# A change to a kernel

A Trainium2 kernel in raw Bass. Each change is traced through the code before it is run; then its result is given, and at the end why.

## The inputs

From the reference program:

~~~python
kernel_name = 'mk_decoder_postln_d4_seqx_r8_6d6d22'
~~~

The reference program's inputs, by name, type and shape:

~~~text
x: float32 [4, 512, 128]
ctx_1024: float32 [4, 154, 128]
mask_BxS2_if1: int32 [4, 154]
mask_BxSxS2_ik0: int32 [4, 512, 154]
mask_BxS2_bk0: bool [4, 154]
L0_attn_Wq: float32 [128, 128]
L0_attn_Wk: float32 [128, 128]
L0_attn_Wv: float32 [128, 128]
L0_xattn_w_q: float32 [128, 128]
L0_xattn_w_k: float32 [128, 128]
L0_xattn_w_v: float32 [128, 128]
L0_xattn_w_o: float32 [128, 128]
L0_ffn_gate_weight: float32 [16, 128]
L0_ffn_e_bias: float32 [16]
L0_ffn_gate_proj: float32 [16, 64, 128]
L0_ffn_up_proj: float32 [16, 64, 128]
L0_ffn_down_proj: float32 [16, 128, 64]
L1_attn_q_proj_weight: float32 [128, 128]
L1_attn_k_proj_weight: float32 [128, 128]
L1_attn_v_proj_weight: float32 [128, 128]
L1_attn_o_proj_weight: float32 [128, 128]
L1_xattn_Wq: float32 [128, 128]
L1_xattn_Wkv: float32 [16, 128]
L1_xattn_Wc: float32 [128, 128]
L1_ffn_ln_g: float32 [128]
L1_ffn_ln_b: float32 [128]
L1_ffn_attn_w: float32 [128, 128]
L1_ffn_attn_b: float32 [128]
L1_ffn_gate_w: float32 [128, 8]
L1_ffn_w1: float32 [8, 128, 512]
L1_ffn_b1: float32 [8, 512]
L1_ffn_w2: float32 [8, 512, 128]
L1_ffn_b2: float32 [8, 128]
L1_ffn_next_w: float32 [128, 128]
L1_ffn_next_b: float32 [128]
L2_attn_wq1: float32 [16, 128, 8]
L2_attn_wk1: float32 [16, 128, 8]
L2_attn_wq2: float32 [16, 128, 8]
L2_attn_wk2: float32 [16, 128, 8]
L2_attn_wv: float32 [16, 128, 8]
L2_attn_ln_gamma: float32 [128]
L2_attn_ln_beta: float32 [128]
L2_attn_lamb: float32 []
L2_xattn_W_kv: float32 [128, 256]
L2_xattn_b_kv: float32 [256]
L2_xattn_W_q: float32 [128, 128]
L2_xattn_b_q: float32 [128]
L2_xattn_W_o: float32 [128, 128]
L2_xattn_b_o: float32 [128]
L2_ffn_gate_w: float32 [128, 64]
L2_ffn_shared_gate_w: float32 [128, 1]
L2_ffn_shared_gate_up_w: float32 [128, 512]
L2_ffn_shared_down_w: float32 [256, 128]
L2_ffn_expert_gate_up_w: float32 [64, 128, 128]
L2_ffn_expert_down_w: float32 [64, 64, 128]
L3_attn_Wqkv: float32 [384, 128]
L3_attn_bqkv: float32 [384]
L3_attn_Wproj: float32 [128, 128]
L3_attn_bproj: float32 [128]
L3_attn_scale: float32 []
L3_xattn_ln_x_g: float32 [128]
L3_xattn_ln_x_b: float32 [128]
L3_xattn_ln_l_g: float32 [128]
L3_xattn_ln_l_b: float32 [128]
L3_xattn_q_gamma: float32 [64]
L3_xattn_k_gamma: float32 [64]
L3_xattn_W_q: float32 [128, 128]
L3_xattn_W_kv: float32 [128, 256]
L3_xattn_W_out: float32 [128, 128]
L3_xattn_b_out: float32 [128]
L3_ffn_Wqkv: float32 [6, 128, 3072]
L3_ffn_q_scale: float32 [6, 64]
L3_ffn_k_scale: float32 [6, 64]
L3_ffn_Wo: float32 [6, 1024, 128]
L3_ffn_ln_g: float32 [6, 128]
L3_ffn_ln_b: float32 [6, 128]
L3_ffn_W1: float32 [6, 128, 682]
L3_ffn_b1: float32 [6, 682]
L3_ffn_W2: float32 [6, 341, 128]
L3_ffn_b2: float32 [6, 128]
~~~

## The kernel

This version passes the check below. Parts that the changes do not touch are left out, as marked.

~~~python
from contextlib import ExitStack
import concourse.bass as bass
from concourse import mybir
F32 = mybir.dt.float32
BF16 = mybir.dt.bfloat16
I32 = mybir.dt.int32
U32 = mybir.dt.uint32
ALU = mybir.AluOpType
ACT = mybir.ActivationFunctionType
AX = mybir.AxisListType
P = 128
B, S, D = 4, 512, 128
CTX = 154
T = B * S
QT = S // P
NT = T // P
WINDOW = 32
H, DH = 16, 8
PAIRS = H // 2
EPS = 1e-5
MASKED = -1e20
KT_CTX = ((0, P), (P, CTX - P))
KT_SELF = tuple((P * i, P) for i in range(QT))
STAGES = tuple(range(12))
Q_PIECES = (0, 0, 1, 1, 0, 2)
K_PIECES = (0, 1, 0, 1, 2, 0)
MAX_ROW = DH * len(Q_PIECES)
KEY_BIAS_ROW = MAX_ROW + 3
def ds(start, size):
    return bass.ds(start, size)
_USED = {}
def room(nc, stack):
    def sbuf(name, shape, dtype=F32):
        _USED[name] = n = _USED.get(name, 0) + 1
        return stack.enter_context(nc.sbuf_tensor(f"{name}_{n}", shape, dtype))
    return sbuf
def signals(nc, stack, *names):
    handles = {}
    for name in (*names, "held"):
        _USED[name] = n = _USED.get(name, 0) + 1
        handles[name] = stack.enter_context(nc.semaphore(f"{name}_{n}"))
    return handles
# ... lines 43 to 45 left out
        def _(sp):
            for handle in s.values():
                sp.sem_clear(handle)
def hold(engine, s, sem, value):
    engine.wait_ge(sem, value)
    engine.sem_inc(s["held"], 1)
class Chain:
    def __init__(self, engine, sem, before=0):
        self.engine, self.sem, self.before, self.n = engine, sem, before, 0
# ... lines 55 to 62 left out
    sbuf = room(nc, stack)
# ... lines 64 to 66 left out
    g.ident = sbuf("identity", [P, P])
    g.ident_bf = sbuf("identity_bf", [P, P], BF16)
# ... lines 69 to 72 left out
    g.select_q = sbuf("select_q", [P, 3, PAIRS * P], BF16)
    g.select_k = sbuf("select_k", [P, 3, PAIRS * P], BF16)
    g.ones_pattern = sbuf("ones_pattern", [1, P], BF16)
    g.max_pattern = sbuf("max_pattern", [6, P], BF16)
    g.ones_bf = sbuf("ones_bf", [1, S], BF16)
# ... lines 78 to 81 left out
    g.bank = [stack.enter_context(nc.psum_tensor(f"bank{i}", [P, S], F32)) for i in range(8)]
# ... lines 83 to 88 left out
            def _(sp):
                sp.dma_start(g.x[:, :, :], io["x"].rearrange("b (t p) d -> p (b t) d", p=P)).then_inc(s["loaded"], 16)
                sp.dma_start(g.xT[:, :], io["xT"]).then_inc(s["loaded"], 16)
                sp.dma_start(g.ctxT[:, :], io["ctxT"]).then_inc(s["loaded"], 16)
                sp.dma_start(g.ident[:, :], io["c_ident"]).then_inc(s["loaded"], 16)
                sp.wait_ge(s["loaded"], 64)
# ... lines 95 to 111 left out
            def _(act):
                act.wait_ge(s["filled"], 4)
                nc.scalar.activation(g.warm[:, :], g.zero[:, :], ACT.Exp).then_inc(s["filled"], 1)
        clear(nc, s)
def finish(nc, g, source, y, w_out=None, bias_row=None):
    moved = source != "tokens"
    with ExitStack() as stack:
        sbuf = room(nc, stack)
# ... lines 120 to 130 left out
        with nc.Block() as block:
# ... lines 132 to 181 left out
            def _(act):
                with act.Fori(0, B // 2) as i:
                    for u in range(2):
                        if moved:
                            b = i * 2 + u
                            src = y[:, ds(b * S, S)] if source == "transposed" else y[:, ds(b * QT, QT), :]
                            dst = y_now[:, u, :]
                            if source == "heads":
                                dst = dst.rearrange("p (t d) -> p t d", t=QT)
# ... lines 191 to 201 left out
            def _(dve):
                with dve.Fori(0, B // 2) as i:
# ... lines 204 to 217 left out
                    for u in range(2):
# ... lines 219 to 221 left out
                        for t in range(QT):
                            nc.vector.tensor_scalar(new[:, u, t, :], z[:, u, t, :], moments[:, u, t, 0:1],
                                                    rstd[:, u, t:t + 1], ALU.subtract, ALU.mult).then_inc(s["new_ready"], 1)
# ... lines 225 to 232 left out
    def __init__(self, w, context, parts, bias=None):
        self.w, self.context, self.parts, self.bias = w, context, parts, bias
class Values:
    def __init__(self, w, context, rows, bias_row=None):
        self.w, self.context, self.rows, self.bias_row = w, context, rows, bias_row
def project(nc, g, projections, values):
    with ExitStack() as stack:
        sbuf = room(nc, stack)
        nk = CTX if values.context else S
        whole = g.ctxT if values.context else g.xT
# ... lines 243 to 249 left out
        with nc.Block() as block:
            @block.gpsimd
            def _(pool):
                with pool.Fori(0, B // 2) as i:
                    for u in range(2):
                        b = i * 2 + u
                        hold(pool, s, s["values_ready"], b + 1)
                        nc.gpsimd.tensor_copy(src[u][:, :], whole[:, ds(b * nk, nk)]).then_inc(s["src_copied"], 1)
            @block.tensor
            def _(pe):
                def products(b, v):
# ... lines 261 to 271 left out
                    for t, (first, count) in enumerate(tiles):
                        lhs = src[v][:, first:first + count]
# ... lines 274 to 280 left out
                pe.sem_inc(s["values_ready"], 2)
# ... lines 282 to 288 left out
            def _(act):
                with act.Fori(0, B // 2) as i:
                    for v in range(2):
                        b = i * 2 + v
                        for j, job in enumerate(projections):
                            u, k = j % 2, (CTX if job.context else S)
                            bias = g.zero[:, 0:1] if job.bias is None else job.bias[:, 0:1]
# ... lines 296 to 303 left out
                            nc.scalar.activation(job.parts[:, 1, ds(b * k, k)], rest[:, u, 0:k],
                                                 ACT.Copy).then_inc(s["second_ready"], 1)
            @block.vector
            def _(dve):
                with dve.Fori(0, B // 2) as i:
                    for v in range(2):
                        b = i * 2 + v
                        for j, job in enumerate(projections):
                            u, k = j % 2, (CTX if job.context else S)
                            here = ds(b * k, k)
                            dve.wait_ge(s["full_ready"], b * n + (j + 1))
                            dve.wait_ge(s["first_ready"], b * n + (j + 1))
                            nc.vector.tensor_tensor(rest[:, u, 0:k], full[:, u, 0:k], job.parts[:, 0, here],
                                                    ALU.subtract).then_inc(s["rest_ready"], 1)
                            dve.wait_ge(s["second_ready"], b * n + (j + 1))
                            nc.vector.tensor_tensor(job.parts[:, 2, here], rest[:, u, 0:k], job.parts[:, 1, here],
                                                    ALU.subtract).then_inc(s["third_ready"], 1)
                            dve.wait_ge(s["third_ready"], b * n + (j + 1))
                        dve.wait_ge(s["values_ready"], b + 3)
                        for t, (first, count) in enumerate(tiles):
                            src_v = g.bank[4 * v + 2][0:count, t * P:(t + 1) * P].rearrange("p (h d) -> p h d", h=H)
                            dst = values.rows[0:count, ds((b * len(tiles) + t) * H, H), 0:DH]
                            nc.vector.tensor_copy(dst, src_v).then_inc(s["values_stored"], 1)
        clear(nc, s)
def attend(nc, g, q_parts, k_parts, rows, out, context, causal=False, key_bias=None, mask=None):
# ... lines 329 to 424 stand in the diff
                                       start=False, stop=True, skip_group_check=True)
            if mask:
                ins = nc.tensor.matmul(bank[:, :], g.ident_bf[0:kn, :], mask[k][0:kn, ds(b * S, S)],
                                       start=False, stop=True, skip_group_check=True)
            if key_bias is not None:
# ... lines 430 to 623 stand in the diff
        s = signals(nc, stack, "loaded", "filled")
        with nc.Block() as block:
            @block.sync
            def _(sp):
                for dst, src in copies:
                    sp.dma_start(dst, src).then_inc(s["loaded"], 16)
                sp.wait_ge(s["loaded"], 16 * len(copies))
            @block.vector
            def _(dve):
                for buffers, value in ((ones, 1.0), (zeros, 0.0)):
                    for dst in buffers:
                        nc.vector.memset(dst, value).then_inc(s["filled"], 1)
        clear(nc, s)
def flat_bias(key_bias):
    return key_bias[:, :, :].rearrange("o b k -> o (b k)")
def context_attention_0(nc, g, io):
    with ExitStack() as stack:
        sbuf = room(nc, stack)
        w = {n: sbuf(f"w_{n}", [P, D]) for n in ("q", "k", "v", "o")}
        q_parts = sbuf("q_parts", [P, 3, T], BF16)
        k_parts = sbuf("k_parts", [P, 3, B * CTX], BF16)
        rows = sbuf("value_rows", [P, B * len(KT_CTX) * H, DH + 1])
        out = sbuf("heads_out", [P, NT, D])
# ... lines 647 to 651 left out
        with ExitStack() as inner:
            s = signals(nc, inner, "biased")
            with nc.Block() as block:
                @block.vector
                def _(dve):
                    nc.vector.tensor_scalar(key_bias[:, :, 0:CTX], keep[:, :].rearrange("o (b k) -> o b k", b=B),
                                            0.0, MASKED, ALU.is_equal, ALU.mult).then_inc(s["biased"], 1)
            clear(nc, s)
        project(nc, g, [Projection(w["q"], False, q_parts), Projection(w["k"], True, k_parts)],
                Values(w["v"], True, rows))
        attend(nc, g, q_parts, k_parts, rows, out, context=True, key_bias=flat_bias(key_bias))
        finish(nc, g, "heads", out, w["o"])
def causal_attention_1(nc, g, io):
    with ExitStack() as stack:
        sbuf = room(nc, stack)
        w = {n: sbuf(f"w_{n}", [P, D]) for n in ("q", "k", "v", "o")}
        q_parts = sbuf("q_parts", [P, 3, T], BF16)
        k_parts = sbuf("k_parts", [P, 3, T], BF16)
# ... lines 670 to 672 left out
        project(nc, g, [Projection(w["q"], False, q_parts), Projection(w["k"], False, k_parts)],
                Values(w["v"], False, rows))
        attend(nc, g, q_parts, k_parts, rows, out, context=False, causal=True)
        finish(nc, g, "heads", out, w["o"])
def remembered_attention_1(nc, g, io):
    with ExitStack() as stack:
        sbuf = room(nc, stack)
        w = {n: sbuf(f"w_{n}", [P, D]) for n in ("q", "k", "v", "o")}
        q_parts = sbuf("q_parts", [P, 3, T], BF16)
        k_parts = sbuf("k_parts", [P, 3, B * CTX], BF16)
# ... lines 683 to 699 left out
                def _(dve):
                    for i in range(B * 2):
                        n = KT_CTX[i % 2][1]
                        v = rows[0:n, i * H:(i + 1) * H, :]
                        nc.vector.tensor_scalar(v, v, taken[0:n, i:i + 1], None, ALU.mult).then_inc(s["weighted"], 1)
            clear(nc, s)
        attend(nc, g, q_parts, k_parts, rows, out, context=True, key_bias=flat_bias(key_bias))
        finish(nc, g, "heads", out, w["o"])
def count_best_rows(nc, g, w_q, iota, ones_column, key_bias, taken):
    with ExitStack() as stack:
        sbuf = room(nc, stack)
# ... lines 711 to 713 left out
        at = sbuf("best_at", [P, QT])
# ... lines 715 to 739 left out
            def _(act):
                with act.Fori(0, B) as b:
                    act.wait_ge(s["q_ready"], b + 1)
                    nc.scalar.activation(qT[:, :], g.bank[0][:, :], ACT.Copy).then_inc(s["q_copied"], 1)
# ... lines 744 to 767 left out
        sbuf = room(nc, stack)
# ... lines 769 to 783 left out
        sbuf = room(nc, stack)
# ... lines 785 to 792 left out
            def _(pool):
                with pool.Fori(0, B) as b:
                    hold(pool, s, s["moments_done"], b * QT + QT)
                    nc.gpsimd.tensor_scalar(shifted[:, :], moments[:, :, 1], EPS, None, ALU.add).then_inc(s["shift_done"], 1)
                    hold(pool, s, s["shift_done"], b + 1)
                    nc.gpsimd.tensor_tensor(rstd[:, :], shifted[:, :], g.power[:, 0:QT], ALU.pow).then_inc(s["rstd_done"], 1)
# ... lines 799 to 830 left out
def context_attention_2(nc, g, io):
    with ExitStack() as stack:
        sbuf = room(nc, stack)
        w = {n: sbuf(f"w_{n}", [P, D]) for n in ("q", "k", "v", "o")}
        q_parts = sbuf("q_parts", [P, 3, T], BF16)
        k_parts = sbuf("k_parts", [P, 3, B * CTX], BF16)
# ... lines 837 to 841 left out
        mask = [sbuf(f"mask{i}", [n, T], BF16) for i, (_, n) in enumerate(KT_CTX)]
# ... lines 843 to 851 left out
                def _(dve):
                    for i in range(2):
                        nc.vector.tensor_scalar(mask[i][:, :], keep[i][:, :], 0.0, MASKED, ALU.is_equal,
                                                ALU.mult).then_inc(s["masked"], 1)
# ... lines 856 to 858 left out
        attend(nc, g, q_parts, k_parts, rows, out, context=True, mask=mask)
        finish(nc, g, "heads", out, w["o"], b_o)
def spread_experts(nc, g, combine, n_experts, parts):
    with ExitStack() as stack:
        sbuf = room(nc, stack)
        split = sbuf("split", [P, 3, NT, n_experts], BF16)
        left = sbuf("split_left", [P, NT, n_experts])
# ... lines 866 to 868 left out
            def _(dve):
                chain = Chain(dve, s["split_done"])
                chain.step(nc.vector.tensor_copy(split[:, 0], combine[:, :, :]))
                chain.step(nc.vector.tensor_tensor(left[:, :, :], combine[:, :, :], split[:, 0], ALU.subtract))
                chain.step(nc.vector.tensor_copy(split[:, 1], left[:, :, :]))
                chain.step(nc.vector.tensor_tensor(split[:, 2], left[:, :, :], split[:, 1], ALU.subtract))
# ... lines 875 to 887 left out
            def _(act):
                for n in range(3 * B):
                    j, b = n % 3, n // 3
                    act.wait_ge(s["turned"], n + 1)
                    nc.scalar.activation(parts[0:n_experts, j, b * S:(b + 1) * S], g.bank[n % 4][0:n_experts, :],
                                         ACT.Copy).then_inc(s["stored"], 1)
# ... lines 894 to 899 left out
            def _(pe):
                for t in range(NT):
                    ins = nc.tensor.matmul(g.bank[t // QT][:, (t % QT) * P:(t % QT) * P + n_out],
                                           g.xT[:, t * P:(t + 1) * P], w[:, 0:n_out], start=True, stop=True)
                    if t % QT == QT - 1:
                        ins.then_inc(s["ready"], 1)
            @block.vector
            def _(dve):
                for b in range(B):
                    dve.wait_ge(s["ready"], b + 1)
                    src = g.bank[b][:, :].rearrange("p (t e) -> p t e", t=QT)[:, :, 0:n_out]
                    nc.vector.tensor_copy(logits[:, b * QT:(b + 1) * QT, :], src).then_inc(s["stored"], 1)
# ... lines 912 to 936 left out
        self.count = sbuf("top_count", [P, NT])
def experts(nc, g, weights, n_pairs, n_experts, parts, select, yT):
    half = T // 2
    with ExitStack() as stack:
        sbuf = room(nc, stack)
# ... lines 942 to 945 left out
        nothing = sbuf("nothing", [P, S], BF16)
# ... lines 947 to 1036 left out
def grouped_experts_0(nc, g, io):
    E, G, K = 16, 4, 4
    with ExitStack() as stack:
        sbuf = room(nc, stack)
# ... lines 1041 to 1059 left out
                def _(act):
                    nc.scalar.activation(scores[:, :, :], logits[:, :, :], ACT.Exp, scale=-1.0).then_inc(s["exp_done"], 1)
# ... lines 1062 to 1098 left out
def limited_experts_2(nc, g, io):
    E, K, CAPACITY = 64, 8, 64
    C = E + 1
    n_pairs = E // 2 + 2
    with ExitStack() as stack:
        sbuf = room(nc, stack)
# ... lines 1105 to 1126 left out
                def _(act):
                    nc.scalar.activation(combine[:, :, E], logits[:, :, E], ACT.Exp, scale=-1.0).then_inc(s["exp_done"], 1)
                    act.wait_ge(s["shifted"], 2)
                    nc.scalar.activation(probs[:, :, :], logits[:, :, 0:E], ACT.Exp).then_inc(s["exp_done"], 1)
# ... lines 1131 to 1177 left out
def fixed_experts_1(nc, g, io):
    E, F = 8, 4
    PACK = 2 * F * P + F + 1
    with ExitStack() as stack:
        sbuf = room(nc, stack)
# ... lines 1183 to 1253 left out
                def _(act):
                    with act.Fori(0, B // 2) as i:
                        for u in range(2):
                            act.wait_ge(s["turned"], i * 2 + u + 1)
                            nc.scalar.activation(znT[:, u, :], g.bank[u][:, :], ACT.Identity, bias=columns[:, 1:2],
                                                 scale=columns[:, 0:1]).then_inc(s["scaled"], 1)
# ... lines 1260 to 1338 left out
        sbuf = room(nc, stack)
# ... lines 1340 to 1371 left out
                act.sem_inc(s["out_done"], 1)
# ... lines 1373 to 1413 left out
        sbuf = room(nc, stack)
# ... lines 1415 to 1433 left out
                def _(pe):
                    pe.wait_ge(s["summed"], 2)
                    nc.tensor.matmul(g.bank[0][:, 0:1], all_ones[:, :], absolute[:, :], start=True,
                                     stop=True).then_inc(s["total"], 1)
# ... lines 1438 to 1444 left out
        block = size // 2
# ... lines 1446 to 1450 left out
    part = view[:, :, first:first + count]
# ... lines 1452 to 1458 left out
        sbuf = room(nc, stack)
# ... lines 1460 to 1467 left out
        minus_max, threshold, count = (sbuf(f"srt_{n}", [P, QT]) for n in ("minus_max", "threshold", "count"))
# ... lines 1469 to 1476 left out
            def _(pool):
                with pool.Fori(0, B // 2) as i:
                    for u in range(2):
                        nc.gpsimd.tensor_copy(src[u][:, :], g.xT[:, ds((i * 2 + u) * S, S)]).then_inc(s["src_copied"], 1)
                    hold(pool, s, s["v_ready"], i * 2 + 2)
# ... lines 1482 to 1605 left out
                        nc.vector.tensor_scalar(minus_max[:, :], first, -1.0, None, ALU.mult).then_inc(s["max_done"], 1)
# ... lines 1607 to 1636 left out
def latent_attention_3(nc, g, io):
    HEADS, WIDE = 2, 64
    TILES = QT + 2
    SELF, ALL = S, S + CTX
    with ExitStack() as stack:
        sbuf = room(nc, stack)
# ... lines 1643 to 1648 left out
        context = sbuf("context", [P, B, 2, D])
# ... lines 1650 to 1660 left out
        maxima, minus_max = sbuf("lat_maxima", [P, 2, 2]), sbuf("lat_minus_max", [P, 2])
        probs = [sbuf(f"lat_probs{u}", [P, ALL]) for u in range(2)]
# ... lines 1663 to 1750 left out
                act.sem_inc(s["exp_done"], 4)
# ... lines 1752 to 1782 left out
                dve.sem_inc(s["out_done"], 2)
# ... lines 1784 to 1819 left out
                        nc.vector.tensor_reduce(maxima[:, u, 0:1], g.bank[2 * u][:, 0:SELF], AX.X, ALU.max).then_inc(s["max_done"], 1)
                        nc.vector.tensor_reduce(maxima[:, u, 1:2], g.bank[2 * u + 1][:, 0:CTX], AX.X, ALU.max).then_inc(s["max_done"], 1)
# ... lines 1822 to 1842 left out
def local_attention_layers_3(nc, g, io):
    LAYERS, HEADS, WIDE = 6, 16, 64
    HP = HEADS * WIDE // P
# ... lines 1846 to 1848 left out
    NC = len(CHUNKS)
    KEYS = WINDOW + P
    PACK = 2 * INNER + NC * P + 2 * NC + 3
    half = WIDE // 2
    TURNED = ((3, 4), (5, 3))
    DIRECT = ((4, 5), (3, 4))
    with ExitStack() as stack:
        sbuf = room(nc, stack)
# ... lines 1857 to 1873 left out
        minus_max, max_left = sbuf("loc_minus_max", [P, QT, 2]), sbuf("loc_max_left", [P, QT, 2])
        max_parts = sbuf("loc_max_parts", [P, QT, 64], BF16)
        max_rows = sbuf("loc_max_rows", [P, S + WINDOW], BF16)
# ... lines 1877 to 1879 left out
        probs = sbuf("loc_probs", [P, 2, 2, 2 * KEYS])
        sum_log, sum_inv = sbuf("loc_sum_log", [P, S]), sbuf("loc_sum_inv", [P, S])
        headsT = sbuf("loc_headsT", [P, HP * S])
# ... lines 1883 to 1886 left out
        inner = [sbuf(f"loc_inner{c}", [P, S]) for c in range(NC)]
        W2_AT = 2 * INNER
        B1_AT = W2_AT + NC * P
        G_AT = B1_AT + 2 * NC
# ... lines 1891 to 1959 left out
                    nc.gpsimd.tensor_copy(pieces[0], minus_max[:, :, :]).then_inc(s["first_done"], 1)
# ... lines 1961 to 1964 left out
                    nc.gpsimd.tensor_copy(pieces[1], max_left[:, :, :]).then_inc(s["second_done"], 1)
# ... lines 1966 to 2399 left out
            def _(sp):
                sp.dma_start(out.rearrange("b (t p) d -> p (b t) d", p=P), g.x[:, :, :]).then_inc(s["stored"], 16)
                sp.wait_ge(s["stored"], 16)
# ... lines 2403 to 2408 left out
    for name, pieces in (("c_select_q", Q_PIECES), ("c_select_k", K_PIECES)):
# ... lines 2410 to 2419 left out
        for part in range(3):
# ... lines 2421 to 2423 left out
    later = np.triu(np.full((P, P), MASKED, np.float32), 1)
# ... lines 2425 to 2439 left out
    at = np.arange(S, dtype=np.float32)
# ... lines 2441 to 2525 left out
~~~

## The check

Each version is built for the chip and then run in the instruction-level simulator with its race detector on. The run must end, and the outputs must be finite and agree with the reference within bounds. A version can fail by a data race, a semaphore race, a deadlock, NaN or inf, wrong values, a read of memory that it has not written, or a refusal by the build. The simulator fills memory that was never written with NaN and refuses most reads of bytes that still belong to an earlier tile.

## Change 1, to the kernel above

~~~diff
--- before.py
+++ after.py
@@ -329,96 +329,108 @@
     nk = CTX if context else S
     ktiles = KT_CTX if context else KT_SELF
     n_kt = len(ktiles)
-    direct_steps = [(e, (2 * q, 2 * q + 1)) for q in range(2) for e in range(2)] if context else \
-                   [(e, (q,)) for q in range(QT) for e in range(2)]
-    turned_steps = [(e, k) for k in range(n_kt) for e in range(2)]
-    nd, nt = len(direct_steps), len(turned_steps)
-    assert nd == nt
-    part = nt // 2
+    direct_steps = ((0, 1), (2, 3)) if context else tuple((q,) for q in range(QT))
+    C = n_kt
+    assert len(direct_steps) == C
     plain = not (causal or mask or key_bias is not None)
     scale = 1.0 / float(DH) ** 0.5
     COLS = 32
+    LAG = 2
+    RING = 4
+    QUAD = PAIRS // 2
     with ExitStack() as stack:
         sbuf = room(nc, stack)
-        q_stack = [sbuf(f"q_stack{u}", [P, S], BF16) for u in range(2)]
-        k_stack = [sbuf(f"k_stack{u}", [P, n_kt * P], BF16) for u in range(2)]
+        q_stack = [sbuf(f"q_stack{u}", [P, S], BF16) for u in range(RING)]
+        k_stack = [sbuf(f"k_stack{u}", [P, n_kt * P], BF16) for u in range(RING)]
         minus_max = sbuf("minus_max", [P, 2, 2, QT])
         max_left = sbuf("max_left", [P, 2, 2, QT])
-        max_parts = sbuf("max_parts", [P, 2, 3, 2, QT], BF16)
+        max_parts = sbuf("max_parts", [P, 2, 2, 3, QT], BF16)
         max_rows = sbuf("max_rows", [6, S], BF16)
-        probs = [sbuf(f"probs{i}", [P, S]) for i in range(nt)]
+        probs = [[sbuf(f"probs{i}_{e}", [P, S]) for e in range(2)] for i in range(RING)]
         pair_rows = [sbuf(f"pair_rows{u}", [P, n_kt, 2, COLS]) for u in range(2)]
         headsT = sbuf("headsT", [P, S])
         recip = sbuf("recip", [P, QT, 4])
-        s = signals(nc, stack, "stack_ready", "q_stacked", "k_stacked", "direct_ready", "max_done",
+        s = signals(nc, stack, "q_built", "k_built", "q_stacked", "k_stacked", "direct_ready", "max_done",
                     "first_done", "left_done", "second_done", "third_done", "max_turned", "max_rows_done",
-                    "q_max_ready", "q_max_stacked", "turned_ready", "exp_done", "values_done", "headsT_copied",
+                    "max_sent", "turned_ready", "exp_done", "values_done", "headsT_copied",
                     "heads_ready", "recip_done", "out_done", "filled", "rows_copied")
+        fills = RING + 2 * RING + 2
         tile_rows = rows[:, :, :].rearrange("p (k h) d -> p k h d", h=H)
-        q_bank, k_bank = (g.bank[0], g.bank[1]), g.bank[2]
+        q_bank, k_bank, x_bank = g.bank[0], g.bank[1], g.bank[2]
         d_bank, t_bank, o_bank = (g.bank[3], g.bank[4]), (g.bank[5], g.bank[6]), g.bank[7]
-        heads_view = k_bank[:, :].rearrange("p (q j d) -> p q j d", q=QT, j=4)
-        def pe_build_q(pe, b, a, u):
-            cols = ds(b * S, S)
+        heads_view = x_bank[:, :].rearrange("p (q j d) -> p q j d", q=QT, j=4)
+        def after(engine, name, count):
+            if not isinstance(count, int) or count > 0:
+                engine.wait_ge(s[name], count)
+        def pairs_of(slot, engine):
+            slot(0, 0, 0)
+            with engine.Fori(0, B - 1) as b:
+                for a in range(1, PAIRS):
+                    slot(b * PAIRS + a, b, a)
+                slot(b * PAIRS + PAIRS, b + 1, 0)
+            for a in range(1, PAIRS):
+                slot((B - 1) * PAIRS + a, B - 1, a)
+        def later(b, a, ahead):
+            if a + ahead < PAIRS:
+                return b, a + ahead
+            return None if isinstance(b, int) and b == B - 1 else (b + 1, a + ahead - PAIRS)
+        def quads_before(b, a):
+            return b * QUAD + (a - 1) // 2
+        def pe_build(pe, n, b, a):
+            after(pe, "q_stacked", n)
             for piece in range(3):
-                nc.tensor.matmul(q_bank[u][:, :], g.select_q[:, piece, ds(a * P, P)], q_parts[:, piece, cols],
-                                 start=(piece == 0), stop=(piece == 2), skip_group_check=True)
-        def pe_build_k(pe, b, a):
-            cols = ds(b * nk, nk)
+                ins = nc.tensor.matmul(q_bank[:, :], g.select_q[:, piece, ds(a * P, P)], q_parts[:, piece, ds(b * S, S)],
+                                       start=(piece == 0), stop=(piece == 2), skip_group_check=True)
+            ins.then_inc(s["q_built"], 1)
+            after(pe, "k_stacked", n)
             for piece in range(3):
-                nc.tensor.matmul(k_bank[:, 0:nk], g.select_k[:, piece, ds(a * P, P)], k_parts[:, piece, cols],
+                nc.tensor.matmul(k_bank[:, 0:nk], g.select_k[:, piece, ds(a * P, P)], k_parts[:, piece, ds(b * nk, nk)],
                                  start=(piece == 0), stop=False, skip_group_check=True)
-            ins = nc.tensor.matmul(k_bank[:, 0:nk], g.ones_pattern[0:1, :], g.ones_bf[0:1, 0:nk],
-                                   start=False, stop=True, skip_group_check=True)
-            ins.then_inc(s["stack_ready"], 1)
-        def pe_direct(pe, b, u, n, step):
-            e, qs = direct_steps[step]
+            nc.tensor.matmul(k_bank[:, 0:nk], g.ones_pattern[0:1, :], g.ones_bf[0:1, 0:nk],
+                             start=False, stop=True, skip_group_check=True).then_inc(s["k_built"], 1)
+        def pe_direct(pe, n, b, ring, k, e):
             rows_e = slice(64 * e, 64 * e + 64)
-            if step == 0:
+            if k == 0 and e == 0:
                 pe.wait_ge(s["q_stacked"], n + 1)
                 pe.wait_ge(s["k_stacked"], n + 1)
-            pe.wait_ge(s["max_done"], n * nd + (step + 1))
-            bank = d_bank[step % 2]
+            pe.wait_ge(s["max_done"], n * 2 * C + (2 * k + e + 3))
+            bank = d_bank[e]
+            qs = direct_steps[k]
             for i, q in enumerate(qs):
                 keys = (q + 1) * P if causal else nk
                 dst = bank[:, i * nk:i * nk + keys]
-                ins = nc.tensor.matmul(dst, q_stack[u][rows_e, q * P:(q + 1) * P], k_stack[u][rows_e, 0:keys],
+                ins = nc.tensor.matmul(dst, q_stack[ring][rows_e, q * P:(q + 1) * P], k_stack[ring][rows_e, 0:keys],
                                        start=True, stop=plain, skip_group_check=True)
                 if causal:
                     ins = nc.tensor.matmul(bank[:, q * P:(q + 1) * P], g.ident_bf[:, :], g.causal_q[:, :],
                                            start=False, stop=True, skip_group_check=True)
                 if mask:
-                    for k, (k0, kn) in enumerate(ktiles):
+                    for kt, (k0, kn) in enumerate(ktiles):
                         ins = nc.tensor.matmul(bank[:, i * nk + k0:i * nk + k0 + kn],
-                                               mask[k][0:kn, ds(b * S + q * P, P)], g.ident_bf[0:kn, 0:kn],
+                                               mask[kt][0:kn, ds(b * S + q * P, P)], g.ident_bf[0:kn, 0:kn],
                                                start=False, stop=True, skip_group_check=True)
                 if key_bias is not None:
                     ins = nc.tensor.matmul(dst, g.ones_bf[0:1, 0:P], key_bias[0:1, ds(b * n_kt * P, nk)],
                                            start=False, stop=True, skip_group_check=True)
             ins.then_inc(s["direct_ready"], 1)
-        def pe_max_rows(pe, u, n, quad):
-            pe.wait_ge(s["third_done"], n + 3)
-            if quad is not None:
-                pe.wait_ge(s["out_done"], quad + 1)
+        def pe_max_rows(pe, n, u, quads):
+            pe.wait_ge(s["third_done"], n + 1)
+            after(pe, "max_rows_done", n)
+            pe.wait_ge(s["out_done"], quads + 1)
             for q in range(QT):
-                lhs = max_parts[:, u, :, :, q].rearrange("p a e -> p (a e)")
-                ins = nc.tensor.matmul(k_bank[0:6, q * P:(q + 1) * P], lhs, g.ident_bf[:, :],
+                lhs = max_parts[:, u, :, :, q].rearrange("p e a -> p (e a)")
+                ins = nc.tensor.matmul(x_bank[0:6, q * P:(q + 1) * P], lhs, g.ident_bf[:, :],
                                        start=True, stop=True, skip_group_check=True)
             ins.then_inc(s["max_turned"], 1)
-        def pe_max(pe, u, n):
-            pe.wait_ge(s["max_rows_done"], n + 1)
-            nc.tensor.matmul(q_bank[u][:, :], g.max_pattern[0:6, :], max_rows[0:6, :],
-                             start=False, stop=True, skip_group_check=True).then_inc(s["q_max_ready"], 1)
-        def pe_turned(pe, b, u, n, step):
-            e, k = turned_steps[step]
+        def pe_turned(pe, n, b, ring, k, e):
             k0, kn = ktiles[k]
             q0 = k0 if causal else 0
             rows_e = slice(64 * e, 64 * e + 64)
-            if step == 0:
-                pe.wait_ge(s["q_max_stacked"], n + 1)
-            pe.wait_ge(s["exp_done"], n * nt + (step + 1))
-            bank = t_bank[step % 2]
-            ins = nc.tensor.matmul(bank[:, q0:S], k_stack[u][rows_e, k0:k0 + P], q_stack[u][rows_e, q0:S],
+            if k == 0 and e == 0:
+                pe.wait_ge(s["max_sent"], n * 32 + 32)
+            pe.wait_ge(s["exp_done"], n * 2 * C + (2 * k + e + 3))
+            bank = t_bank[e]
+            ins = nc.tensor.matmul(bank[:, q0:S], k_stack[ring][rows_e, k0:k0 + P], q_stack[ring][rows_e, q0:S],
                                    start=True, stop=plain, skip_group_check=True)
             if causal:
                 ins = nc.tensor.matmul(bank[:, q0:q0 + P], g.ident_bf[:, :], g.causal_k[:, :],
@@ -430,194 +442,205 @@
                 ins = nc.tensor.matmul(bank[:, :], key_bias[0:1, ds(b * n_kt * P + k0, P)], g.ones_bf[0:1, :],
                                        start=False, stop=True, skip_group_check=True)
             ins.then_inc(s["turned_ready"], 1)
-        def pe_values(pe, u, n, quad, half):
-            if half == 0:
+        def pe_values(pe, n, a, k):
+            u = a % 2
+            if k == 0:
                 pe.wait_ge(s["rows_copied"], n + 1)
-                if u == 0:
-                    pe.wait_ge(s["headsT_copied"], quad + 1)
-            pe.wait_ge(s["exp_done"], n * nt + (part * (half + 1) + 2))
-            for step in range(part * half, part * (half + 1)):
-                e, k = turned_steps[step]
-                q0 = ktiles[k][0] if causal else 0
+                pe.wait_ge(s["headsT_copied"], n + 1)
+            pe.wait_ge(s["exp_done"], n * 2 * C + (2 * k + 6))
+            q0 = ktiles[k][0] if causal else 0
+            for e in range(2):
                 at = 64 * u + COLS * e
-                ins = nc.tensor.matmul(o_bank[at:at + COLS, q0:S], pair_rows[u][:, k, e, :], probs[step][:, q0:S],
+                ins = nc.tensor.matmul(o_bank[at:at + COLS, q0:S], pair_rows[u][:, k, e, :],
+                                       probs[(a * C + k) % RING][e][:, q0:S],
                                        start=(k == 0), stop=(k == n_kt - 1), skip_group_check=True)
             ins.then_inc(s["values_done"], 1)
-        def pe_turn_heads(pe, quad):
-            pe.wait_ge(s["headsT_copied"], quad + 2)
+        def pe_turn_heads(pe, n, rows_before):
+            pe.wait_ge(s["headsT_copied"], n + 2)
+            pe.wait_ge(s["max_rows_done"], rows_before)
             for q in range(QT):
-                ins = nc.tensor.transpose(k_bank[:, q * P:(q + 1) * P], headsT[:, q * P:(q + 1) * P], g.ident[:, :])
+                ins = nc.tensor.transpose(x_bank[:, q * P:(q + 1) * P], headsT[:, q * P:(q + 1) * P], g.ident[:, :])
             ins.then_inc(s["heads_ready"], 1)
-        def act_step(act, n, step):
-            e, k = turned_steps[step]
+        def act_exp(act, n, a, k):
             k0, kn = ktiles[k]
             q0 = k0 if causal else 0
-            act.wait_ge(s["turned_ready"], n * nt + (step + 1))
-            act.wait_ge(s["values_done"], n * 2 + (step // part + 2))
-            nc.scalar.activation(probs[step][0:kn, q0:S], t_bank[step % 2][0:kn, q0:S], ACT.Exp,
-                                 scale=scale).then_inc(s["exp_done"], 1)
-        def act_build(act, u, n):
-            act.wait_ge(s["stack_ready"], n + 1)
-            nc.scalar.activation(q_stack[u][:, :], q_bank[u][:, :], ACT.Copy).then_inc(s["q_stacked"], 1)
-        def act_max(act, u, n):
-            act.wait_ge(s["q_max_ready"], n + 1)
-            nc.scalar.activation(q_stack[u][:, :], q_bank[u][:, :], ACT.Copy).then_inc(s["q_max_stacked"], 1)
-        def act_heads(act, quad):
-            act.wait_ge(s["values_done"], quad * 4 + 7)
-            act.wait_ge(s["out_done"], quad + 1)
-            nc.scalar.activation(headsT[:, :], o_bank[:, :], ACT.Copy).then_inc(s["headsT_copied"], 1)
-        def dve_build(dve, u, n):
-            dve.wait_ge(s["stack_ready"], n + 1)
-            nc.vector.tensor_copy(k_stack[u][:, 0:nk], k_bank[:, 0:nk]).then_inc(s["k_stacked"], 1)
-        def dve_direct(dve, u, n, step):
-            e, qs = direct_steps[step]
-            if step == 0:
-                dve.wait_ge(s["third_done"], n + 1)
-            dve.wait_ge(s["direct_ready"], n * nd + (step + 1))
-            keys = (qs[0] + 1) * P if causal else nk
-            view = d_bank[step % 2][:, 0:len(qs) * keys].rearrange("p (q k) -> p q k", q=len(qs))
-            nc.vector.tensor_reduce(minus_max[:, u, e, qs[0]:qs[0] + len(qs)], view, AX.X, ALU.max,
-                                    negate=True).then_inc(s["max_done"], 1)
-        def dve_max(dve, u, n):
-            dve.wait_ge(s["max_turned"], n + 3)
-            nc.vector.tensor_copy(max_rows[0:6, :], k_bank[0:6, :]).then_inc(s["max_rows_done"], 1)
-        def dve_out(dve, b, j, quad):
-            dve.wait_ge(s["heads_ready"], quad + 1)
+            for e in range(2):
+                act.wait_ge(s["turned_ready"], n * 2 * C + (2 * k + e + 1))
+                act.wait_ge(s["values_done"], n * C + (k + 2))
+                nc.scalar.activation(probs[(a * C + k) % RING][e][0:kn, q0:S], t_bank[e][0:kn, q0:S], ACT.Exp,
+                                     scale=scale).then_inc(s["exp_done"], 1)
+        def act_stack(act, n, ring):
+            act.wait_ge(s["q_built"], n + 1)
+            nc.scalar.activation(q_stack[ring][:, :], q_bank[:, :], ACT.Copy).then_inc(s["q_stacked"], 1)
+        def act_rows(act, n):
+            act.wait_ge(s["max_turned"], n + 3)
+            after(act, "max_sent", n * 32)
+            nc.scalar.activation(max_rows[0:6, :], x_bank[0:6, :], ACT.Copy).then_inc(s["max_rows_done"], 1)
+        def act_heads(act, n, a, quads):
+            u = a % 2
+            act.wait_ge(s["values_done"], n * C + (C + 5))
+            act.wait_ge(s["heads_ready"], quads + 1)
+            half = slice(64 * u, 64 * u + 64)
+            nc.scalar.activation(headsT[half, :], o_bank[half, :], ACT.Copy).then_inc(s["headsT_copied"], 1)
+        def dve_stack(dve, n, ring):
+            dve.wait_ge(s["k_built"], n + 1)
+            nc.vector.tensor_copy(k_stack[ring][:, 0:nk], k_bank[:, 0:nk]).then_inc(s["k_stacked"], 1)
+        def dve_max(dve, n, u, k):
+            qs = direct_steps[k]
+            for e in range(2):
+                if k == 0 and e == 0:
+                    after(dve, "third_done", n - 1)
+                dve.wait_ge(s["direct_ready"], n * 2 * C + (2 * k + e + 1))
+                keys = (qs[0] + 1) * P if causal else nk
+                view = d_bank[e][:, 0:len(qs) * keys].rearrange("p (q k) -> p q k", q=len(qs))
+                nc.vector.tensor_reduce(minus_max[:, u, e, qs[0]:qs[0] + len(qs)], view, AX.X, ALU.max,
+                                        negate=True).then_inc(s["max_done"], 1)
+        def dve_out(dve, b, j, quads):
+            dve.wait_ge(s["heads_ready"], quads + 2)
             nc.vector.reciprocal(recip[:, :, :], heads_view[:, :, :, DH]).then_inc(s["recip_done"], 1)
-            dve.wait_ge(s["recip_done"], quad + 1)
+            dve.wait_ge(s["recip_done"], quads + 1)
             dst = out[:, ds(b * QT, QT), ds(j * 4 * DH, 4 * DH)].rearrange("p q (j d) -> p q j d", j=4)
             nc.vector.tensor_tensor(dst, heads_view[:, :, :, 0:DH],
                                     recip[:, :, :].unsqueeze(3).to_broadcast([P, QT, 4, DH]),
                                     ALU.mult).then_inc(s["out_done"], 1)
         def pool_rows(pool, b, a, u, n):
-            hold(pool, s, s["values_done"], n * 2 + 1)
+            hold(pool, s, s["values_done"], n * C + (5 - C))
             nc.gpsimd.tensor_copy(pair_rows[u][:, :, :, 0:DH + 1],
                                   tile_rows[:, ds(b * n_kt, n_kt), ds(a * 2, 2), :]).then_inc(s["rows_copied"], 1)
         def pool_max(pool, u, n):
-            hold(pool, s, s["max_done"], n * nd + (nd + 2))
+            hold(pool, s, s["max_done"], n * 2 * C + (2 * C + 4))
             hold(pool, s, s["max_turned"], n + 1)
-            m, left, pieces = minus_max[:, u], max_left[:, u], max_parts[:, u]
-            nc.gpsimd.tensor_copy(pieces[:, 0], m).then_inc(s["first_done"], 1)
+            m, left = minus_max[:, u], max_left[:, u]
+            pieces = [max_parts[:, u, :, i, :] for i in range(3)]
+            nc.gpsimd.tensor_copy(pieces[0], m).then_inc(s["first_done"], 1)
             hold(pool, s, s["first_done"], n + 1)
-            nc.gpsimd.tensor_tensor(left, m, pieces[:, 0], ALU.subtract).then_inc(s["left_done"], 1)
+            nc.gpsimd.tensor_tensor(left, m, pieces[0], ALU.subtract).then_inc(s["left_done"], 1)
             hold(pool, s, s["left_done"], n + 1)
-            nc.gpsimd.tensor_copy(pieces[:, 1], left).then_inc(s["second_done"], 1)
+            nc.gpsimd.tensor_copy(pieces[1], left).then_inc(s["second_done"], 1)
             hold(pool, s, s["second_done"], n + 1)
-            nc.gpsimd.tensor_tensor(pieces[:, 2], left, pieces[:, 1], ALU.subtract).then_inc(s["third_done"], 1)
-        last = PAIRS - 1
+            nc.gpsimd.tensor_tensor(pieces[2], left, pieces[1], ALU.subtract).then_inc(s["third_done"], 1)
         with nc.Block() as block:
+            @block.sync
+            def _(sp):
+                with sp.Fori(0, B) as b:
+                    with sp.Fori(0, PAIRS // RING) as m:
+                        for ring in range(RING):
+                            n = b * PAIRS + m * RING + ring
+                            hold(sp, s, s["max_rows_done"], n + 1)
+                            for e in range(2):
+                                row = 64 * e + MAX_ROW
+                                sp.dma_start(q_stack[ring][row:row + 3, :],
+                                             max_rows[3 * e:3 * e + 3, :]).then_inc(s["max_sent"], 16)
             @block.tensor
             def _(pe):
-                def pair(b, u, n, quad, following, first=False):
-                    pe_max_rows(pe, u, n, quad if u else None)
-                    if following:
-                        pe_build_q(pe, *following, 1 - u)
-                    pe_max(pe, u, n)
-                    if following:
-                        pe_build_k(pe, *following)
-                    for half in range(2):
-                        for step in range(part * half, part * (half + 1)):
-                            pe_turned(pe, b, u, n, step)
-                            if following:
-                                pe_direct(pe, following[0], 1 - u, n + 1, step)
-                    if u == 0 and not first:
-                        if following:
-                            pe.wait_ge(s["k_stacked"], n + 2)
-                        pe_turn_heads(pe, quad - 1)
-                    pe_values(pe, u, n, quad, 0)
-                    pe_values(pe, u, n, quad, 1)
+                def lagged(n, b, a, k):
+                    if k >= LAG:
+                        pe_values(pe, n, a, k - LAG)
+                    elif isinstance(n, int) and n == 0:
+                        return
+                    else:
+                        pe_values(pe, n - 1, (a - 1) % PAIRS, C - LAG + k)
+                def slot(n, b, a):
+                    after_rows, after_build = C // 2 - 1, C // 2 if C > 2 else 0
+                    for k in range(C):
+                        for e in range(2):
+                            pe_turned(pe, n, b, a % RING, k, e)
+                        ahead = later(b, a, 2)
+                        if ahead:
+                            for e in range(2):
+                                pe_direct(pe, n + 2, ahead[0], (a + 2) % RING, k, e)
+                        lagged(n, b, a, k)
+                        if k == after_rows and later(b, a, 1):
+                            pe_max_rows(pe, n + 1, (a + 1) % 2, quads_before(b, a) if a or not isinstance(n, int) else 0)
+                        if k == after_build and later(b, a, 3):
+                            pe_build(pe, n + 3, *later(b, a, 3))
+                    if a % 2 == 0 and not (isinstance(n, int) and n == 0):
+                        pe_turn_heads(pe, n, n + 2)
                 pe.sem_inc(s["max_turned"], 2)
-                pe.sem_inc(s["values_done"], 3)
-                pe.wait_ge(s["filled"], 4 + nt)
-                pe_build_q(pe, 0, 0, 0)
-                pe_build_k(pe, 0, 0)
-                for step in range(nd):
-                    pe_direct(pe, 0, 0, 0, step)
-                pair(0, 0, 0, 0, (0, 1), first=True)
-                def inner(b):
-                    with pe.Fori(0, PAIRS // 2 - 1) as m:
-                        n, quad = b * PAIRS + m * 2, b * (PAIRS // 2) + m
-                        pair(b, 1, n + 1, quad, (b, m * 2 + 2))
-                        pair(b, 0, n + 2, quad + 1, (b, m * 2 + 3))
-                with pe.Fori(0, B - 1) as b:
-                    inner(b)
-                    n, quad = b * PAIRS + last, b * (PAIRS // 2) + (PAIRS // 2 - 1)
-                    pair(b, 1, n, quad, (b + 1, 0))
-                    pair(b + 1, 0, n + 1, quad + 1, (b + 1, 1))
-                inner(B - 1)
-                n, quad = B * PAIRS - 1, B * (PAIRS // 2) - 1
-                pair(B - 1, 1, n, quad, None)
-                pe_turn_heads(pe, quad)
+                pe.sem_inc(s["values_done"], 5)
+                pe.sem_inc(s["heads_ready"], 1)
+                pe.wait_ge(s["filled"], fills)
+                pe_build(pe, 0, 0, 0)
+                pe_build(pe, 1, 0, 1)
+                for k in range(C):
+                    for e in range(2):
+                        pe_direct(pe, 0, 0, 0, k, e)
+                pe_build(pe, 2, 0, 2)
+                for k in range(C):
+                    for e in range(2):
+                        pe_direct(pe, 1, 0, 1, k, e)
+                pe_max_rows(pe, 0, 0, 0)
+                pairs_of(slot, pe)
+                n = B * PAIRS - 1
+                for k in range(C - LAG, C):
+                    pe_values(pe, n, PAIRS - 1, k)
+                pe.wait_ge(s["out_done"], B * QUAD)
+                pe_turn_heads(pe, n + 1, n + 1)
             @block.scalar
             def _(act):
-                def pair(u, n, quad, following=True, first=False):
-                    act_max(act, u, n)
-                    if following:
-                        act_build(act, 1 - u, n + 1)
-                    for step in range(nt):
-                        if step == part and u == 0 and not first:
-                            act_heads(act, quad - 1)
-                        act_step(act, n, step)
-                act.sem_inc(s["exp_done"], 2)
-                act.sem_inc(s["headsT_copied"], 1)
-                act_build(act, 0, 0)
-                pair(0, 0, 0, first=True)
-                def inner(b):
-                    with act.Fori(0, PAIRS // 2 - 1) as m:
-                        n, quad = b * PAIRS + m * 2, b * (PAIRS // 2) + m
-                        pair(1, n + 1, quad)
-                        pair(0, n + 2, quad + 1)
-                with act.Fori(0, B - 1) as b:
-                    inner(b)
-                    n, quad = b * PAIRS + last, b * (PAIRS // 2) + (PAIRS // 2 - 1)
-                    pair(1, n, quad)
-                    pair(0, n + 1, quad + 1)
-                inner(B - 1)
-                pair(1, B * PAIRS - 1, B * (PAIRS // 2) - 1, following=False)
-                act_heads(act, B * (PAIRS // 2) - 1)
+                def slot(n, b, a):
+                    first = isinstance(n, int) and n == 0
+                    act_exp(act, n, a, 0)
+                    if C > 2:
+                        act_exp(act, n, a, 1)
+                    if later(b, a, 1):
+                        act_rows(act, n + 1)
+                    if C > 2:
+                        if not first:
+                            act_heads(act, n - 1, a - 1, quads_of(b, a - 1))
+                        act_exp(act, n, a, 2)
+                    if later(b, a, 3):
+                        act_stack(act, n + 3, (a + 3) % RING)
+                    act_exp(act, n, a, C - 1)
+                    if C == 2 and not first:
+                        act_heads(act, n - 1, a - 1, quads_of(b, a - 1))
+                def quads_of(b, a):
+                    return b * QUAD + a // 2
+                act.sem_inc(s["exp_done"], 4)
+                act.sem_inc(s["headsT_copied"], 2)
+                for n in range(3):
+                    act_stack(act, n, n)
+                act_rows(act, 0)
+                pairs_of(slot, act)
+                n = B * PAIRS - 1
+                act_heads(act, n, PAIRS - 1, n // 2)
             @block.gpsimd
             def _(pool):
-                pool.sem_inc(s["third_done"], 2)
-                pool.wait_ge(s["filled"], 4 + nt)
+                pool.wait_ge(s["filled"], fills)
                 with pool.Fori(0, B) as b:
                     with pool.Fori(0, PAIRS // 2) as m:
                         for u in range(2):
-                            pool_max(pool, u, b * PAIRS + m * 2 + u)
-                            pool_rows(pool, b, m * 2 + u, u, b * PAIRS + m * 2 + u)
+                            n = b * PAIRS + m * 2 + u
+                            pool_max(pool, u, n)
+                            pool_rows(pool, b, m * 2 + u, u, n)
             @block.vector
             def _(dve):
-                def pair(b, u, n, quad, following=True, first=False, before=None):
-                    dve_max(dve, u, n)
-                    if following:
-                        dve_build(dve, 1 - u, n + 1)
-                        for step in range(nd):
-                            dve_direct(dve, 1 - u, n + 1, step)
-                    if u == 0 and not first:
-                        dve_out(dve, *before, quad - 1)
-                dve.sem_inc(s["max_done"], 2)
+                def slot(n, b, a):
+                    for k in range(C):
+                        if k == C - 1 and later(b, a, 3):
+                            dve_stack(dve, n + 3, (a + 3) % RING)
+                        if later(b, a, 2):
+                            dve_max(dve, n + 2, a % 2, k)
+                    if a == 0 and not (isinstance(n, int) and n == 0):
+                        dve_out(dve, b - 1, QUAD - 1, b * QUAD - 1)
+                    elif a % 2 == 0 and a:
+                        dve_out(dve, b, a // 2 - 1, b * QUAD + (a // 2 - 1))
+                dve.sem_inc(s["max_done"], 4)
                 dve.sem_inc(s["out_done"], 1)
-                for buffer in (*k_stack, *pair_rows, *probs):
-                    whole = buffer[:, :] if buffer in k_stack or buffer in probs else \
-                        buffer[:, :, :, :].rearrange("p k e d -> p (k e d)")
-                    nc.vector.memset(whole, 0.0).then_inc(s["filled"], 1)
-                dve.wait_ge(s["filled"], 4 + nt)
-                dve_build(dve, 0, 0)
-                for step in range(nd):
-                    dve_direct(dve, 0, 0, step)
-                pair(0, 0, 0, 0, first=True)
-                def inner(b):
-                    with dve.Fori(0, PAIRS // 2 - 1) as m:
-                        n, quad = b * PAIRS + m * 2, b * (PAIRS // 2) + m
-                        pair(b, 1, n + 1, quad)
-                        pair(b, 0, n + 2, quad + 1, before=(b, m))
-                with dve.Fori(0, B - 1) as b:
-                    inner(b)
-                    n, quad = b * PAIRS + last, b * (PAIRS // 2) + (PAIRS // 2 - 1)
-                    pair(b, 1, n, quad)
-                    pair(b + 1, 0, n + 1, quad + 1, before=(b, PAIRS // 2 - 1))
-                inner(B - 1)
-                pair(B - 1, 1, B * PAIRS - 1, B * (PAIRS // 2) - 1, following=False)
-                dve_out(dve, B - 1, PAIRS // 2 - 1, B * (PAIRS // 2) - 1)
+                for buffer in (*k_stack, *(buffer for couple in probs for buffer in couple)):
+                    nc.vector.memset(buffer[:, :], 0.0).then_inc(s["filled"], 1)
+                for buffer in pair_rows:
+                    nc.vector.memset(buffer[:, :, :, :], 0.0).then_inc(s["filled"], 1)
+                dve.wait_ge(s["filled"], fills)
+                dve_stack(dve, 0, 0)
+                dve_stack(dve, 1, 1)
+                for k in range(C):
+                    dve_max(dve, 0, 0, k)
+                dve_stack(dve, 2, 2)
+                for k in range(C):
+                    dve_max(dve, 1, 1, k)
+                pairs_of(slot, dve)
+                dve_out(dve, B - 1, QUAD - 1, B * QUAD - 1)
         clear(nc, s)
 def load(nc, g, copies, ones=(), zeros=()):
     with ExitStack() as stack:
~~~

### Trace

1. Hunk by hunk.
 - Hunk 1, setup: steps become `C = n_kt` (4 self, 2 context) times `e`. `q_stack` and `k_stack` become rings of 4, `probs` 4×2, `max_parts` is `[P,2,2,3,QT]`. Semaphores are renamed and `max_sent` is new. `x_bank` is bank 2, `k_bank` bank 1, `q_bank` bank 0.
 - Hunk 1, helpers: `pe_build`, `pe_direct`, `pe_max_rows` and `pe_turned` are recounted; the `pe_max` matmul goes.
 - Hunk 2: values, heads, ACT, DVE and Pool helpers are recounted. A new SP program sends `max_rows` into `q_stack` by DMA. `pairs_of` drives `slot` on PE, ACT and DVE.

2. Loop cover. `pairs_of` calls slot 0, then for b=0..2 slots 8b+1..8b+7 and 8b+8, then 25..31: 32 slots. `later(b,a,3)` is None only for n=29,30,31, and PE `pe_build`, ACT `act_stack` and DVE `dve_stack` use that same test. `later(b,a,2)` pairs `pe_direct` with `dve_max`. Each side has 32 items.

3. Double-buffer counts. Direct step t=n·2C+2k+e waits `max_done` t+3; the seed is 4, so step t-2, the last user of `d_bank[e]`, is reduced. `pe_turned` waits `exp_done` t+3, seed 4: the same for `t_bank[e]`. `pe_values` waits n·2C+2k+6, which covers both exps of group k. `act_exp` on group G=nC+k waits `values_done` G+2, seed 5: group G-4 has been read, exactly the ring of 4. The index `(a*C+k)%RING` is consistent across batches because 8C is a multiple of 4.

4. Do padding rows in `probs` stay zero? For C=2, slots 1 and 3 always hold k=1 (26 rows), slots 0 and 2 hold k=0, so rows 26 and up of slots 1 and 3 keep the memset zero. For C=4 causal, the slot equals k, and values read the same `q0:S` that the exp wrote. Fills: 4+8+2=14, and `fills` is 4+8+2.

5. Maxima. `pool_max(n)` waits `max_done` for all of pair n (2C(n+1)+4), and `max_turned` n+1 (seed 2), so `pe_max_rows(n-2)` has read `max_parts[u]`. `dve_max(n)` waits `third_done` n-1, so pair n-2 has been read; n=0 and 1 skip properly. `pieces[i]` is `[P,2,QT]`, matching `m`. The lhs `"p e a -> p (e a)"` has strides 12 and 4, merging to 6 columns of step 4, giving row 3e+a. SP sends rows `3*e:3*e+3` to `64*e+48..50`. The orders agree. The definitions of `max_pattern`, `ones_pattern` and the selectors are left out; `KEY_BIAS_ROW = MAX_ROW + 3` fits three maximum rows there.

6. Does the DMA race with direct's reads of `q_stack[ring]`? Direct n → `direct_ready` → `max_done` → `third_done` → `max_turned` → `max_rows_done` n+1 → SP. Ordered. `pe_turned` waits `max_sent` n·32+32, the full sum of both DMAs; the Trainium skill's page on DMA warns that a shared semaphore may be filled by a later DMA. Here pair n+1's DMAs need `act_rows(n+1)`, which waits `max_sent` (n+1)·32 first. So only pair n's two DMAs are in flight, and their full count is the value waited on. That same wait protects `max_rows` from overwrite.

7. Ring reuse. `act_stack(n+3)` overwrites ring (n-1)%4 after `q_built` n+4, a PE matmul issued after `pe_turned(n-1)`; that turned also followed `max_sent` for n-1. Matmuls complete in program order, so the reads and the DMA are past. `dve_stack` follows through `k_built` likewise.

8. `x_bank` has four users. `pe_max_rows(n+1)` in slot n waits `max_rows_done` n+1 and `out_done` quads+1. Turns issued before slot n number (n-1)//2; slot 8: 4·1+(-1)//2=3, which is right (slots 2,4,6). `pe_turn_heads(n, n+2)` waits `max_rows_done` n+2, so `act_rows(n+1)` has read. The final turn waits `out_done` 16 = 1+15, `headsT_copied` 34 = 2+32 and `max_rows_done` 32. `dve_out` waits `heads_ready` quad+2, seed 1. All match.

9. `headsT` and `o_bank`. `act_heads(n)` waits `values_done` nC+C+5, all of pair n, and `heads_ready` n//2+1, so earlier quads have been transposed; with a-1=-1, `u` is 1 and quads is 4b-1, both right. `pe_values(n,·,0)` waits `headsT_copied` n+1, i.e. pair n-2 copied.
 Can PE write pair n's half while ACT reads pair n-1's half? Yes: nothing orders them, and both are in bank 7. The write covers 64u..64u+63, the read the other 64 partitions, so the quadrants are disjoint. The Trainium skill's PSUM page measured different quadrants of one bank as clean, and `start` clears bits only on quadrants written. It closes on hardware; a checker by whole bank would object.

10. Deadlock, C=4, slot n. PE: turned 0, direct 0, values(n-1,2); turned 1, direct 1, values(n-1,3), max_rows(n+1); turned 2, direct 2, values(n,0), build(n+3); turned 3, direct 3, values(n,1), turn if even. ACT: exp 0, exp 1, rows(n+1), heads(n-1), exp 2, stack(n+3), exp 3. Each ACT wait is on an earlier PE item. `max_rows(n+1)` needs `pool_max(n+1)`, whose directs ran in slot n-1, after `pool_rows(n)`, which needs values(n-2), finished in slot n-1. DVE takes max(n+2, 0..2), stack, max 3; the build comes before direct 3. No cycle.

11. C=2, slot n. PE: turned 0, direct 0, values(n-1,0), max_rows(n+1), build(n+3), turned 1, direct 1, values(n-1,1), turn if even. ACT: exp 0, rows, stack, exp 1, heads(n-1). values(n-1,0) needs `headsT_copied` n, from heads(n-3), long issued. Turn at n needs heads(n-1), after values(n-1,1). DVE stack needs the k=0 build. No cycle.

12. Start. PE: build 0, 1, direct 0, build 2, direct 1, max_rows 0. DVE: stack 0, 1, max 0, stack 2, max 1. ACT: stack 0, 1, 2, rows 0. Build 1 needs stacks 0 on both; build 2 needs stacks 1. `max_rows(0)` needs `out_done` 1, the seed. Slot 0 needs `max_sent` 32. It runs.

13. Remaining places. `pair_rows[u]`: `pool_rows` waits nC+5-C, i.e. values of n-2. `held` is now incremented by SP and Pool, but no printed line waits on it. The lines at the head of `clear` are left out. SBUF growth is about 12 KiB for context (probs +8, stacks about +3) and 4 KiB for self; the total cannot be formed. ACT and DVE read PSUM, the DMA touches only SBUF with matching bf16, and Pool stays in SBUF.

14. Weighing. No count disagreed, and no cycle or unordered overlap of bytes appeared. The riskiest new access is the DMA into `q_stack` rows 48..50 and 112..114, closed by `pe.wait_ge(s["max_sent"], n * 32 + 32)` with `after(act, "max_sent", n * 32)`. The residual risks are the shared bank 7 at quadrant granularity and the unseen row patterns. The forecast is a pass.

Verdict before the run: it passes the check (chance of passing: 80 in 100).

### Result

The version passed the check. It also gave the right result on a Trainium2 chip.

## Why change 1 passed

A near version failed with a data race:

~~~text
PsumBankConflict: PSUM bank conflict (core 0): PE WRITE(bank2) and the earlier DVE READ(bank2) both use PSUM bank 2, partitions 0-31, and nothing orders them: the earlier instruction is DVE instruction #741 and engine PE is only synchronized with DVE instructions through #739.
Prior Instruction I-4351 : DVE TensorTensor wait:S[recip_done_1]>=15 out=[dt.float32@heads_out_1_set+1600:[[2048, 128], [128, 4], [1, 32]]] in=[dt.float32@bank2_set:[[512, 128], [32, 16], [1, 8]], dt.float32@recip_1_set:[[16, 128], [1, 16], [0, 8]]] op=AluOpType.mult  update:S[out_done_1]++1
[cut]
~~~

From that version to this one:

~~~diff
--- before.py
+++ after.py
@@ -575,4 +575,5 @@
                 for k in range(C - LAG, C):
                     pe_values(pe, n, PAIRS - 1, k)
+                pe.wait_ge(s["out_done"], B * QUAD)
                 pe_turn_heads(pe, n + 1, n + 1)
             @block.scalar
~~~

The easiest place to break is the last use of bank 2, `x_bank`. Inside the loop, a turn at even slot n follows `pe_max_rows` for pair n+1, which holds `pe.wait_ge(s["out_done"], quads + 1)`. Slot 31 has no next pair, so it builds no maximum rows. The last such wait is in slot 30: `quads_before` gives 3·4 + 5//2 = 14, so it waits for 15, the seed plus quads 0 to 13. Slot 30 then turns quad 14 into bank 2. The final `pe_turn_heads(pe, n + 1, n + 1)` overwrites it with quad 15, and its own waits, `headsT_copied` 34 and `max_rows_done` 32, are both on ACT work.

The added `pe.wait_ge(s["out_done"], B * QUAD)` waits for 16, the seed plus quads 0 to 14. Without it the message names DVE instruction #741, I-4351, a multiply after `recip_done_1` ≥ 15, which is quad 14, with PE synchronized only through #739. The code decides the missing order; the message and the Trainium skill's PSUM page both forbid the unordered same-bank, same-quadrant access. In the old kernel `pe_max_rows` of pair 31 waited for `quad + 1` = 16 at the start of that pair, ahead of the last turn.

The trace in hindsight. The forecast was right. Step 8 decided it: the final turn waits for `out_done` 16 = 1 + 15, the wait the near version lacked, though step 14 ranked the DMA into `q_stack` as riskier.
Step 10 is false in "Each ACT wait is on an earlier PE item": `act_rows` also waits for `max_sent`, which SP's DMAs raise.
Step 13 is false in "about 12 KiB for context": 8 for `probs`, 2 for `q_stack` and 1 for `k_stack` make 11 KiB.
The pass settles the simulator's side of step 9's doubt about bank 7, and the printed message names partitions 0-31; the chip run gave the right result. Step 5 rested on left-out pattern definitions, and step 13 on an unformed space total and the left-out head of `clear`.

To carry over. When a loop is re-pipelined so that its last trip skips a helper, check whether that helper's wait also ordered a later reuse of a shared PSUM bank, and count the wait needed in the epilogue.
